# A change to a kernel

A Trainium2 kernel in raw Bass. Each change is traced through the code before it is run; then its result is given, and at the end why.

## The inputs

From the reference program:

~~~python
kernel_name = 'mk_xattn_ffn_d2_seqx_r4_843b65'
~~~

The reference program's inputs, by name, type and shape:

~~~text
x: float32 [2, 512, 256]
ctx_1024: float32 [2, 1024, 256]
fside_Bx16xSxS2_0: float32 [2, 16, 512, 1024]
fside_SxS2_0: float32 [512, 1024]
mask_1x1xSxS2_bk1: bool [1, 1, 512, 1024]
mask_BxS2_bf0: bool [2, 1024]
L0_xattn_Wq: float32 [256, 256]
L0_xattn_bq: float32 [256]
L0_xattn_Wk: float32 [256, 256]
L0_xattn_bk: float32 [256]
L0_xattn_Wv: float32 [256, 256]
L0_xattn_bv: float32 [256]
L0_xattn_Wo: float32 [256, 256]
L0_xattn_bo: float32 [256]
L0_ffn_router_w: float32 [256, 8]
L0_ffn_w0_kernel: float32 [8, 256, 1368]
L0_ffn_w1_kernel: float32 [8, 256, 1368]
L0_ffn_wo_kernel: float32 [8, 1368, 256]
L1_xattn_Wq: float32 [256, 256]
L1_xattn_bq: float32 [256]
L1_xattn_Wk: float32 [256, 256]
L1_xattn_bk: float32 [256]
L1_xattn_Wv: float32 [256, 256]
L1_xattn_bv: float32 [256]
L1_xattn_Wo: float32 [256, 256]
L1_xattn_bo: float32 [256]
L1_ffn_conf_w: float32 [8, 256]
L1_ffn_conf_b: float32 [8]
L1_ffn_gate_w: float32 [8, 1024, 256]
L1_ffn_up_w: float32 [8, 1024, 256]
L1_ffn_down_w: float32 [8, 256, 1024]
L1_ffn_wealth: float32 [8]
~~~

## The kernel

This version passes the check below. Parts that the changes do not touch are left out, as marked.

~~~python
from contextlib import ExitStack, contextmanager
import concourse.bass as bass
from concourse import mybir
F32 = mybir.dt.float32
BF16 = mybir.dt.bfloat16
U8 = mybir.dt.uint8
U32 = mybir.dt.uint32
I32 = mybir.dt.int32
ALU = mybir.AluOpType
ACT = mybir.ActivationFunctionType
AX = mybir.AxisListType
P = 128
B, SQ, SK, D = 2, 512, 1024, 256
# ... lines 14 to 40 left out
class Prog:
# ... lines 42 to 56 left out
    def sb(self, ctx, name, shape, dt):
        return ctx.enter_context(self.nc.sbuf_tensor(name, shape, dt))
# ... lines 59 to 61 left out
        both = self.V[0][:].rearrange("p k h d -> p (k h d)").rearrange("p (i t n) -> p i t n", i=2, t=DT)
# ... lines 63 to 72 left out
    def banks(self, ctx, name, n):
        return ctx.enter_context(self.nc.psum_tensor(name, [P, n, 512], F32))
def identities(pr, pool, zero, done):
    nc = pr.nc
    nc.gpsimd.memset(pr.ident[:], 0.0).then_inc(zero, 1)
# ... lines 78 to 80 left out
    nc.gpsimd.affine_select(out=pr.ident[:], in_=pr.ident[:], compare_op=ALU.not_equal, fill=1.0,
# ... lines 82 to 85 left out
    nc.gpsimd.tensor_copy(pr.ident_bf[:], pr.ident[:]).then_inc(done, 1)
    for p in range(3):
        blk = slice(32 * p, 32 * p + 32)
        pool.wait_ge(done, 3 + p)
        nc.gpsimd.tensor_copy(pr.ident3[blk], pr.ident[blk, blk]).then_inc(done, 1)
    pool.wait_ge(done, 6)
def passed(eng, step):
    eng.sem_inc(step, 1)
class RowPass:
    def __init__(self, pr, c, l, m, tag):
        self.pr, self.l, self.m = pr, l, m
        self.junk = pr.sb(c, f"junk{tag}", [P, 2, 512], F32)
        self.ps = pr.banks(c, f"s_ps{tag}", 2)
        self.ready, self.done = pr.sem(f"s_ready{tag}"), pr.sem(f"mx_done{tag}")
        self.step = pr.sem(f"row_step{tag}")
    def scores(self, pe, jobs):
        for u, j in jobs:
# ... lines 103 to 105 left out
            pe.matmul(self.ps[:, j % 2], stack(self.pr.Q[b], MROW, i % 2, h, slice(qt * P, (qt + 1) * P)),
                      stack(self.pr.K[b], MROW, i % 2, h, slice(half * 512, (half + 1) * 512)),
                      start=True, stop=True).then_inc(self.ready, 1)
    def maxima(self, dve, jobs):
        mx = self.m.mx
        for u, j in jobs:
# ... lines 112 to 119 left out
            self.pr.nc.vector.tensor_tensor_reduce(out=self.junk[:, j % 2], in0=self.ps[:, j % 2],
# ... lines 121 to 124 left out
    after = [(u, j) for u in range(1, NU) for j in range(32)]
# ... lines 126 to 137 left out
class RowRing:
    BANKS = 3
    def __init__(self, pr, c, l, m, first, plan):
        self.pr, self.l, self.m, self.first = pr, l, m, first
        self.junk = pr.sb(c, f"junk{l}", [P, self.BANKS, 512], F32)
        self.ps = pr.banks(c, f"s_ps{l}", self.BANKS)
# ... lines 144 to 147 left out
        if first == 0:
            order += [("job", 0, j) for j in range(26)] + [("turn", 0, 0)]
            order += [("job", 0, j) for j in range(26, 32)] + [("turn", 0, 1)]
        for u in range(NU):
            for kt in range(KT):
                order += [("job", *x) for x in plan[u, kt][:3]]
                if u + 1 < NU and kt in TURN_AT:
                    order.append(("turn", u + 1, TURN_AT.index(kt)))
# ... lines 156 to 167 left out
    def scores(self, pe, jobs):
        for u, j in jobs:
# ... lines 170 to 172 left out
            pe.matmul(self.ps[:, self.bank("job", u, j)],
# ... lines 174 to 176 left out
    def maxima(self, dve, jobs):
        mx = self.m.mx
        for u, j in jobs:
# ... lines 180 to 186 left out
            self.pr.nc.vector.tensor_tensor_reduce(out=self.junk[:, self.bank("job", u, j)],
                                                   in0=self.ps[:, self.bank("job", u, j)],
# ... lines 189 to 200 left out
    def turn(self, pe, u, c2):
        pe.wait_ge(self.cut_done, (u - self.first) * 2 + c2 + 1)
        self.free(pe, "turn", u, c2)
        out = self.ps[:, self.bank("turn", u, c2)].bitcast(BF16)
        for q in range(2 * QT):
            mm = pe.transpose(out[STACK:ROWS, q * P:(q + 1) * P], self.m.mpart[:, c2, q], self.pr.ident_bf[:])
        mm.then_inc(self.turned, 1)
    def write(self, act, u, c2):
# ... lines 209 to 211 left out
        self.pr.nc.scalar.activation(rows.rearrange("p o h q -> p (o h q)"),
                                     self.ps[:, self.bank("turn", u, c2)].bitcast(BF16)[STACK:ROWS],
# ... lines 214 to 229 left out
class FirstMax:
    def __init__(self, pr, c, m):
        self.pr, self.m = pr, m
        self.ps = c.enter_context(pr.nc.psum_tensor("m_ps_first", [P, 1024], BF16))
# ... lines 234 to 241 left out
    def turn(self, pe, c2):
        pe.wait_ge(self.cut_done, c2 + 1)
        if c2:
            pe.wait_ge(self.row_done, 1)
        for q in range(2 * QT):
            mm = pe.transpose(self.ps[STACK:ROWS, q * P:(q + 1) * P], self.m.mpart[:, c2, q], self.pr.ident_bf[:])
        mm.then_inc(self.turned, 1)
    def write(self, act, c2):
        act.wait_ge(self.turned, c2 + 1)
        self.pr.nc.scalar.activation(self.pr.Q[0][STACK:ROWS, 0, 2 * c2:2 * c2 + 2].rearrange("p h q -> p (h q)"),
                                     self.ps[STACK:ROWS, :], ACT.Copy).then_inc(self.row_done, 1)
def opening(pr, m):
    nc, t = pr.nc, pr.t
    with pr.stage() as c:
# ... lines 256 to 273 left out
        row = RowPass(pr, c, 0, m, "_first")
        top = FirstMax(pr, c, m)
        top_f32 = top.ps[:].bitcast(F32)
        turned_w = pr.sb(c, "ahead_turned", [P, 2, 512], F32)
        ahead = RouterAhead(pr, c, 0, m, turned_w, row.ps[:, 0], top_f32[:, 64:72], top_f32)
# ... lines 279 to 285 left out
        s_rstd, s_y, s_tr, s_yT = (pr.sem(f"an0_{x}") for x in ("rstd_done", "y", "tr", "yT"))
        ready, hi_done, rest_done = pr.sem("kq_ready"), pr.sem("kq_hi_done"), pr.sem("kq_rest_done")
# ... lines 288 to 307 left out
        with nc.Block() as block:
            @block.sync
            def _(sp):
# ... lines 311 to 317 left out
                tokens(1)
                sp.wait_ge(const_done, 2)
                for b in range(B):
                    sp.dma_start(pr.K[b][STACK:ROWS].rearrange("p s h k -> p (s h) k"),
                                 const[:].unsqueeze(1).broadcast_to([4, 2 * HG, SK])).then_inc(const_in, 16)
                    sp.dma_start(pr.Q[b][PADROW:PADROW + 1].rearrange("p s h q -> p (s h) q"),
                                 const[1:2, 0:SQ].unsqueeze(1).broadcast_to([1, 2 * HG, SQ])).then_inc(const_in, 16)
                sp.wait_ge(ctx_in[1], 16)
                sp.dma_start(wv[:], t["wvT0"].rearrange("(t p) n -> p t n", p=P)).then_inc(wv_in, 16)
                sp.dma_start(m.bv[:], t["bv0"].partition_broadcast(P)).then_inc(wv_in, 16)
                sp.dma_start(mrow[:], t["mask"].rearrange("(t p) k -> p t k", p=P)).then_inc(m_in, 16)
                sp.dma_start(mcol[:], t["maskT"].rearrange("(t p) k -> p t k", p=P)).then_inc(m_in, 16)
                ahead.load_router(sp)
                def split_done(n):
                    sp.wait_ge(hi_done, n + 1)
                    sp.wait_ge(mid_done, n + 1)
                    sp.wait_ge(lo_done, n + 1)
                def k_out_of(i, b, last):
                    split_done(last)
                    keys_out(pr, sp, 0, [k_parts[:, p] for p in range(3)], k_out[i][b], i, b)
                def q_out_of(i, b, last):
# ... lines 339 to 350 stand in the diff
                k_stack(pr, sp, 0, 0, 1)
                sp.wait_ge(m.q_out[0][1], 48)
                q_stack(pr, sp, 0, 0, 1)
                for b in range(B):
                    k_out_of(1, b, 4)
                    q_out_of(1, b, 5)
                for b in range(B):
                    for i in (2, 3):
                        q_out_of(i, b, 6 + b)
                for b in range(B):
                    for i in (2, 3):
                        k_out_of(i, b, 9 + 2 * b)
                for i in range(NG):
                    for b in range(B):
                        sp.wait_ge(k_out[i][b], 48)
                        sp.wait_ge(m.q_out[i][b], 48)
            @block.gpsimd
            def _(pool):
                g = nc.gpsimd
                identities(pr, pool, id_zero, id_done)
                g.memset(const[:], 1.0).then_inc(const_done, 1)
                pool.wait_ge(const_done, 1)
                g.memset(const[0:1], 0.0).then_inc(const_done, 1)
                pool.wait_ge(wq_in, 48)
                g.tensor_scalar(bq[:], bq[:], 0.25, None, ALU.mult).then_inc(wq_done, 1)
                g.tensor_scalar(by_inner(wq[:]), by_head(wq_raw), 0.25, None, ALU.mult).then_inc(wq_done, 1)
                top.fill(pool)
                for b in range(B):
                    g.memset(pr.V[b][:], 1.0)
                def low(n):
                    if n < NA:
                        pool.wait_ge(rest_done, n + 1)
                    pool.wait_ge(mid_done, n + 1)
# ... lines 384 to 390 stand in the diff
                       allow_small_or_imprecise_dtypes=True)
                g.iota(pr.place[:], pattern=[[1, CAP]], base=0, channel_multiplier=0,
                       allow_small_or_imprecise_dtypes=True)
                for n in range(NA, NC):
                    pool.wait_ge(full_done, n - NA + 1)
                    pool.wait_ge(hi_done, n + 1)
                    pool.wait_ge(lo_done, n - 2)
                    g.tensor_tensor(rest[:, n % 3], full[:, n % 2], part(n, 0), ALU.subtract).then_inc(drest_done, 1)
                    if n > NA:
                        low(n - 1)
                    if n == NA + 2:
                        top.cut(pool, row, 0)
                low(NC - 1)
                pool.wait_ge(v_kept, NV // 2 - OWN)
                g.tensor_tensor(m.vals[:, OWN:NV // 2], m.vals[:, OWN:NV // 2],
                                m.bv[:].unsqueeze(1).broadcast_to([P, NV // 2 - OWN, D]), ALU.add).then_inc(v_sum, 1)
                top.cut(pool, row, 1)
                pool.wait_ge(v_sum, 1)
                ahead.finish(pool, 2)
            @block.tensor
            def _(pe):
                def cell(n, ks=range(DT)):
                    kind, dt, ch = cells[n]
                    w, src = (wk, ctxT) if kind == "k" else (wq, pr.yT)
                    for k in ks:
                        if k == 0:
# ... lines 417 to 424 left out
                            elif n >= NA + 3:
                                pe.wait_ge(full_done, n - 2 - NA)
                                pe.wait_ge(hi_done, n - 2)
# ... lines 428 to 431 left out
                def turn(half):
                    for j in range(2):
                        pe.wait_ge(s_y, 4 * half + 2 * j + 2)
                        if half:
                            pe.wait_ge(s_yT, j + 1)
                        for i in range(2):
                            for k in range(DT):
                                mm = pe.transpose(v_ps[:, j, (k * 2 + i) * P:(k * 2 + i + 1) * P],
                                                  pr.y[:, 4 * half + 2 * j + i, k * P:(k + 1) * P], pr.ident[:])
                        mm.then_inc(s_tr, 1)
# ... lines 442 to 448 left out
                    for k in range(DT):
                        mm = pe.matmul(v_ps[:, n % 2, 0:D], ctxT[:, k, n * P:(n + 1) * P], wv[:, k],
                                       start=(k == 0), stop=(k == DT - 1))
                    mm.then_inc(v_ready, 1)
                pe.wait_ge(id_done, 1)
                for n in range(24):
                    pe.transpose(kq_ps[:, 2, 0:P], pr.ident[:], pr.ident[:])
                cell(0)
                turn(0)
                cell(1)
                cell(2)
                turn(1)
                cell(3)
                cell(4)
                cell(5)
                cell(6)
                cell(7)
                pe.wait_ge(wv_in, 32)
                value(0)
                value(1)
                pe.wait_ge(id_zero, 3)
# ... lines 470 to 475 stand in the diff
                pe.wait_ge(ahead.wn_done, 1)
                pe.wait_ge(pr.load[0][0], 16 * N_DMA)
                for r in range(NC - NA):
                    jobs = jobs_of(r)
                    row.scores(pe, jobs[:2])
                    cell(NA + r, (0,))
                    row.scores(pe, jobs[2:4])
# ... lines 483 to 490 stand in the diff
                    value(2 * OWN + 2 * r)
                    row.scores(pe, jobs[1:])
                    value(2 * OWN + 2 * r + 1)
                    if r == 1:
                        top.turn(pe, 0)
                pe.wait_ge(pr.load[0][1], 16 * N_DMA)
                row.scores(pe, NEXT[:3])
                pe.wait_ge(hi_done, NA + 2)
                pe.wait_ge(full_done, 2)
                ahead.old_part(pe, range(4, 8), kq_ps[:, 0])
                top.turn(pe, 1)
                row.scores(pe, NEXT[3:])
                pe.wait_ge(full_done, 3)
                for n in range(2):
                    pe.matmul(kq_ps[:, 1, 0:D], pr.ident[:], ctxT[:, 0, 0:D], start=True, stop=True)
            @block.scalar
            def _(act):
                a = nc.scalar
                act.dma_start(wk_raw, t["wkT0"].rearrange("(t p) n -> p t n", p=P)).then_inc(wk_in, 16)
                bias_in(act, bk, t["bk0"], wk_in)
                for i in range(4):
# ... lines 512 to 517 stand in the diff
                    a.activation(root[:, h], var[:, h], ACT.Sqrt).then_inc(s_root, 1)
                def turned_out(j):
                    act.wait_ge(s_tr, j + 1)
                    a.activation(pr.yT[:, :, 2 * j * P:2 * (j + 1) * P],
                                 v_ps[:, j % 2].rearrange("p (k n) -> p k n", k=DT), ACT.Copy).then_inc(s_yT, 1)
                def high(n):
                    act.wait_ge(ready, n + 1)
                    if cells[n][0] == "q":
                        act.wait_ge(wq_done, 1)
                    a.activation(part(n, 0), kq_ps[:, n % 3], ACT.Identity, bias=bias(n)).then_inc(hi_done, 1)
                def whole(n):
                    if n >= NA + 2:
                        act.wait_ge(drest_done, n - NA - 1)
                    a.activation(full[:, n % 2], kq_ps[:, n % 3], ACT.Identity, bias=bias(n)).then_inc(full_done, 1)
                def middle(n):
                    if n < NA:
                        act.wait_ge(rest_done, n + 1)
                    else:
                        act.wait_ge(drest_done, n - NA + 1)
                    a.activation(part(n, 1), rest[:, n % 3], ACT.Copy).then_inc(mid_done, 1)
                act.wait_ge(wk_in, 48)
                a.activation(by_inner(wk[:]), by_head(wk_raw), ACT.Copy).then_inc(wk_done, 1)
# ... lines 540 to 561 left out
                ahead.keep_scalar(act)
# ... lines 563 to 568 left out
                for n in range(NA, NC):
# ... lines 570 to 574 left out
                    if n == NA + 2:
                        ahead.store_new(act)
                        ahead.store_old(act, range(0, 4), ahead.out_ps, 1)
# ... lines 578 to 584 left out
                ahead.store_old(act, range(4, 8), kq_ps[:, 0], 2)
                top.write(act, 1)
            @block.vector
            def _(dve):
# ... lines 589 to 616 left out
                def remainder(n):
                    dve.wait_ge(hi_done, n + 1)
# ... lines 619 to 638 left out
                ahead.centre(dve)
# ... lines 640 to 643 left out
                    value_out(n)
                for r in range(8):
                    row.maxima(dve, jobs_of(r))
                row.maxima(dve, NEXT)
class RouterAhead:
    def __init__(self, pr, c, l, m, junk, turn_ps, sum_ps, out_ps):
        self.pr, self.l, self.m = pr, l, m
        self.wo_T, self.bo_T = junk[:, 0], junk[:, 1, 0:DT * P]
        self.turn_ps, self.sum_ps, self.out_ps = turn_ps, sum_ps, out_ps
        self.bo_col = pr.sb(c, f"bo_col{l}", [P, DT], F32)
        self.out = pr.sb(c, f"ahead{l}", [P, 96], F32)
        self.std = pr.sb(c, f"std_old{l}", [P, NT], F32)
        self.rw_in, self.wt_in, self.bc_in = (pr.sem(f"{x}{l}") for x in ("rw_in", "wt_in", "bc_in"))
        self.sum_ready, self.wt_ready = pr.sem(f"rsum_{l}"), pr.sem(f"wt_ready{l}")
        self.old_ready, self.new_ready = pr.sem(f"ahead_old{l}"), pr.sem(f"ahead_new{l}")
        self.wc_done, self.wn_done, self.bn_done = (pr.sem(f"{x}{l}") for x in ("wc_done", "wn_done", "bn_done"))
        self.out_done, self.fin = pr.sem(f"ahead_out{l}"), pr.sem(f"ahead_fin{l}")
    def load_router(self, eng):
        t = self.pr.t
        eng.dma_start(self.pr.rw[:], t[("router", "confT")[self.l]].rearrange("(t p) e -> p t e", p=P)
                      ).then_inc(self.rw_in, 16)
# ... lines 665 to 670 stand in the diff
        pe.wait_ge(self.rw_in, 16)
        for k in range(DT):
            mm = pe.matmul(self.sum_ps, self.pr.ones[:], self.pr.rw[:, k], start=(k == 0), stop=(k == DT - 1))
        mm.then_inc(self.sum_ready, 1)
    def turn(self, pe):
        pe.wait_ge(self.wt_in, 16)
        for k in range(DT):
            for n in range(DT):
                mm = pe.transpose(self.turn_ps[:, (k * DT + n) * P:(k * DT + n + 1) * P],
                                  self.m.wo[:, k, n * P:(n + 1) * P], self.pr.ident[:])
        mm.then_inc(self.wt_ready, 1)
    def old_part(self, pe, tiles, ps):
        pr = self.pr
        pe.wait_ge(self.wc_done, 1)
        for g in tiles:
            for k in range(DT):
                mm = pe.matmul(ps[:, g * 8:(g + 1) * 8], pr.yT[:, k, g * P:(g + 1) * P], pr.wc[:, k],
                               start=(k == 0), stop=(k == DT - 1))
        mm.then_inc(self.old_ready, 1)
    def new_part(self, pe):
        pr = self.pr
        pe.wait_ge(self.wn_done, 1)
        for k in range(DT):
            for n in range(DT):
                pe.matmul(self.out_ps[:, 72 + 8 * k:80 + 8 * k], self.wo_T[:, (k * DT + n) * P:(k * DT + n + 1) * P],
                          pr.wc[:, n], start=(n == 0), stop=(n == DT - 1))
        pe.wait_ge(self.bn_done, DT)
        for n in range(DT):
            mm = pe.matmul(self.out_ps[:, 88:96], self.bo_T[:, n * P:(n + 1) * P], pr.wc[:, n],
                           start=(n == 0), stop=(n == DT - 1))
        mm.then_inc(self.new_ready, 1)
# ... lines 702 to 704 left out
        self.pr.nc.vector.scalar_tensor_tensor(out=self.pr.wc[:], in0=self.sum_ps.unsqueeze(1).broadcast_to([P, DT, 8]),
                                               scalar=-1.0 / D, in1=self.pr.rw[:],
                                               op0=ALU.mult, op1=ALU.add).then_inc(self.wc_done, 1)
    def keep(self, dve):
        dve.wait_ge(self.wt_ready, 1)
        self.pr.nc.vector.tensor_copy(self.wo_T, self.turn_ps).then_inc(self.wn_done, 1)
# ... lines 711 to 713 left out
    def spread(self, pool):
        pool.wait_ge(self.bc_in, 16 * DT)
        for n in range(DT):
            self.pr.nc.gpsimd.tensor_scalar(self.bo_T[:, n * P:(n + 1) * P], self.pr.ones[:], self.bo_col[:, n:n + 1],
                                            None, ALU.mult).then_inc(self.bn_done, 1)
    def store_old(self, act, tiles, ps, n):
        act.wait_ge(self.old_ready, n)
        at = slice(tiles[0] * 8, (tiles[-1] + 1) * 8)
        self.pr.nc.scalar.activation(self.out[:, at], ps[:, at], ACT.Copy).then_inc(self.out_done, 1)
# ... lines 723 to 740 left out
class NormSteps:
    def __init__(self, pr, c, tag):
        self.pr, self.tag = pr, tag
# ... lines 744 to 748 left out
        self.s_mv, self.s_rstd = (pr.sem(f"{tag}_{x}") for x in ("mv", "rstd"))
        self.s_y, self.s_tr, self.s_yT = (pr.sem(f"{tag}_{x}") for x in ("y", "tr", "yT"))
    def vector(self, dve):
        nc, pr = self.pr.nc, self.pr
# ... lines 753 to 758 left out
        nc, pr = self.pr.nc, self.pr
# ... lines 760 to 766 left out
        nc, pr = self.pr.nc, self.pr
# ... lines 768 to 780 left out
        nc, pr = self.pr.nc, self.pr
# ... lines 782 to 789 left out
    def tensor(self, pe, ps, use=None):
        for j in range(NT // 2):
# ... lines 792 to 794 left out
            for i in range(2):
                for k in range(DT):
                    mm = pe.transpose(ps[:, j % 2, (k * 2 + i) * P:(k * 2 + i + 1) * P],
                                      self.pr.y[:, 2 * j + i, k * P:(k + 1) * P], self.pr.ident[:])
# ... lines 799 to 803 left out
    def scalar(self, act, ps, between=None):
# ... lines 805 to 808 left out
        for j in range(NT // 2):
            act.wait_ge(self.s_tr, j + 1)
            self.pr.nc.scalar.activation(self.pr.yT[:, :, 2 * j * P:2 * (j + 1) * P],
                                         ps[:, j % 2].rearrange("p (k n) -> p k n", k=DT),
# ... lines 813 to 817 left out
def bias_in(eng, dst, src, done):
    for i in range(2):
        at = slice(i * HG * DH, (i + 1) * HG * DH)
        eng.dma_start(dst[at], src[at].rearrange("(h d) t -> d h t", h=HG)).then_inc(done, 16)
# ... lines 822 to 835 left out
def keys_out(pr, eng, l, parts, done, i, b):
    dst = scratch(pr, "k_scr", l, i, b, SK)
    at = i % 2 * HG * DH
    for p in range(3):
        eng.dma_start(dst[:, p], parts[p][at:at + HG * DH, i // 2, b * SK:(b + 1) * SK]).then_inc(done, 16)
# ... lines 841 to 845 left out
class Queries:
    CH = TOK // 512
    NQ = DT * CH
    def __init__(self, pr, c, m, prob, tps, qps):
        self.pr, self.m, self.tps, self.qps = pr, m, tps, qps
# ... lines 851 to 853 left out
        flat = prob[:].rearrange("p i h q -> p (i h q)")
        self.wq_raw, self.wq = (flat[:, i * 512:(i + 1) * 512].rearrange("p (t n) -> p t n", t=DT) for i in range(2))
        self.full, self.rest = (flat[:, i * 1024:(i + 1) * 1024].rearrange("p (i n) -> p i n", i=2) for i in (1, 2))
        self.padin = flat[0:B, 3072:3072 + SK // 4].bitcast(U8)
        self.padbf = flat[0:B, 3584:3584 + SK // 2].bitcast(BF16)
        self.w_in, self.p_in, self.wq_done = (pr.sem(x) for x in ("wq_in1", "p_in1", "wq_done1"))
        self.b4, self.ready, self.full_done, self.hi_done = (pr.sem(f"{x}1") for x in ("bq4_", "q_ready", "q_full_", "q_hi"))
        self.rest_done, self.mid_done, self.lo_done, self.s_pad = (
            pr.sem(f"{x}1") for x in ("q_rest_", "q_mid", "q_lo", "s_pad"))
    def part(self, n, p):
        dt, ch = divmod(n, self.CH)
        return self.m.q_parts[:, p, dt, ch * 512:(ch + 1) * 512]
    def send(self, sp, i, b):
        n = i // 2 * self.CH + b
        sp.wait_ge(self.hi_done, n + 1)
        sp.wait_ge(self.mid_done, n + 1)
        sp.wait_ge(self.lo_done, n + 1)
        queries_out(self.pr, sp, 1, self.m, i, b)
    def sync(self, sp, ahead):
        pr, m, t = self.pr, self.m, self.pr.t
        sp.dma_start(self.wq_raw, t["wqT1"].rearrange("(t p) n -> p t n", p=P)).then_inc(self.w_in, 16)
# ... lines 875 to 881 stand in the diff
        sp.dma_start(m.bv[:], t["bv1"].partition_broadcast(P)).then_inc(m.ctx_in, 16)
        sp.wait_ge(self.s_pad, 1)
# ... lines 884 to 889 stand in the diff
            q_stack(pr, sp, 1, 0, b)
        for part in range(3):
            sp.dma_start(m.bias3[32 * part:32 * part + 32], t["mask_scr"][part]
                         .rearrange("(j r) k q -> r j (k q)", r=32)).then_inc(m.bias3_in, 16)
        for i in range(1, NG):
            for b in range(B):
                self.send(sp, i, b)
    def pool(self, pool):
        self.norm.pool(pool)
        pool.wait_ge(self.w_in, 48)
        self.pr.nc.gpsimd.tensor_copy(by_inner(self.wq), by_head(self.wq_raw)).then_inc(self.wq_done, 1)
    def tensor(self, pe, ahead):
        self.norm.tensor(pe, self.tps)
        pe.wait_ge(self.wq_done, 1)
        for n in range(self.NQ):
            dt, ch = divmod(n, self.CH)
            pe.wait_ge(self.norm.s_yT, NT // 4 * (ch + 1))
            for k in range(DT):
                mm = pe.matmul(self.qps[:, n], self.wq[:, k, dt * P:(dt + 1) * P],
                               self.pr.yT[:, k, ch * 512:(ch + 1) * 512], start=(k == 0), stop=(k == DT - 1))
# ... lines 910 to 916 stand in the diff
            act.wait_ge(self.rest_done, n + 1)
            a.activation(self.part(n, 1), self.rest[:, n % 2], ACT.Copy).then_inc(self.mid_done, 1)
        def pad_rows():
            act.wait_ge(self.p_in, 16)
            a.activation(self.padbf, self.padin, ACT.Copy, scale=-BIG).then_inc(self.s_pad, 1)
        self.norm.scalar(act, self.tps, pad_rows)
        act.wait_ge(self.w_in, 48)
        a.activation(self.bq4[:], self.bq[:], ACT.Copy, scale=0.25).then_inc(self.b4, 1)
        act.wait_ge(self.b4, 1)
        for n in range(self.NQ):
            dt = n // self.CH
            act.wait_ge(self.ready, n + 1)
            if n >= 2:
                act.wait_ge(self.rest_done, n - 1)
            a.activation(self.full[:, n % 2], self.qps[:, n], ACT.Identity, bias=self.bq4[:, dt:dt + 1],
                         scale=0.25).then_inc(self.full_done, 1)
            a.activation(self.part(n, 0), self.qps[:, n], ACT.Identity, bias=self.bq4[:, dt:dt + 1],
                         scale=0.25).then_inc(self.hi_done, 1)
            if n >= 1:
                middle(n - 1)
        middle(self.NQ - 1)
    def vector(self, dve, ahead):
        v = self.pr.nc.vector
        def low(n):
            dve.wait_ge(self.mid_done, n + 1)
            v.tensor_tensor(self.part(n, 2), self.rest[:, n % 2], self.part(n, 1), ALU.subtract).then_inc(self.lo_done, 1)
        self.norm.vector(dve)
        for n in range(self.NQ):
            dve.wait_ge(self.full_done, n + 1)
            dve.wait_ge(self.hi_done, n + 1)
            if n >= 2:
                dve.wait_ge(self.lo_done, n - 1)
            v.tensor_tensor(self.rest[:, n % 2], self.full[:, n % 2], self.part(n, 0),
                            ALU.subtract).then_inc(self.rest_done, 1)
            if n >= 1:
# ... lines 952 to 959 stand in the diff
    nc, t = pr.nc, pr.t
    with pr.stage() as c:
        K, Q, V, load = pr.K, pr.Q, pr.V, pr.load[l]
        prob = pr.sb(c, f"prob{l}", [P, 2, HG, SQ], F32)
        mx = m.mx
        plan = row_plan(EARLY if l == 0 else 0)
        row = RowRing(pr, c, l, m, 1 - l, plan)
        st_ps = pr.banks(c, f"st_ps{l}", 4)
        o_ps = pr.banks(c, f"o_ps{l}", 1)
        x_bias = pr.sem(f"x_bias{l}")
        st_ready, exp_done, pv_done = (pr.sem(f"{x}{l}") for x in ("st_ready", "exp_done", "pv_done"))
        pool_step, sp_step = (pr.sem(f"{x}_step{l}") for x in ("pool", "sp"))
        evac_done, v_copied = (pr.sem(f"{x}{l}") for x in ("evac_done", "v_copied"))
        v_ready, v_read, v_sum = (pr.sem(f"{x}{l}") for x in ("v1_ready", "v1_read", "v1_sum"))
        if l == 1:
            ask = Queries(pr, c, m, prob, row.ps, st_ps)
            ahead = RouterAhead(pr, c, 1, m, row.junk, row.ps[:, 2], o_ps[:, 0, 64:72], o_ps[:, 0])
        if l == 0:
            cols = pr.sb(c, "mask1_cols", [P, KT, SQ], F32)
            cparts = pr.sb(c, "mask1_parts", [P, 3, KT, SQ], BF16)
            cols_in, cut_step, cut_done, cut_out = (pr.sem(x) for x in ("cols_in", "cut_step", "cut_done", "cut_out"))
        with nc.Block() as block:
            @block.sync
            def _(sp):
                if l == 1:
                    ask.sync(sp, ahead)
# ... lines 986 to 1012 left out
            def _(pool):
# ... lines 1014 to 1039 left out
                if l == 1:
                    ask.pool(pool)
                    row.fill(pool)
                    ahead.spread(pool)
# ... lines 1044 to 1056 left out
                    pool.wait_ge(ask.norm.s_rstd, 5)
                    ahead.deviation(pool, ask.norm.var, ask.norm.rstd)
                    ahead.finish(pool, 1)
# ... lines 1060 to 1082 left out
            def _(pe):
                pe.sem_inc(pv_done, 2)
                def head_scores(u, kt, h):
# ... lines 1086 to 1090 left out
                    pe.matmul(st_ps[:, h], stack(K[b], ROWS, i % 2, h, slice(kt * P, (kt + 1) * P)),
                              stack(Q[b], ROWS, i % 2, h, slice(0, SQ)), start=True, stop=False)
                def head_bias(kt, h):
                    if l == 0:
                        mm = pe.matmul(st_ps[:, h], pr.ident_bf[:], m.bias_hi[:, kt], start=False, stop=True)
                    else:
                        for j in range(4):
                            mm = pe.matmul(st_ps[32 * j:32 * j + 32, h], pr.ident3[:], m.bias3[:, j, kt],
# ... lines 1099 to 1102 left out
                    pe.wait_ge(exp_done, u * 16 + 2 * kt + 4)
                    if kt == 0:
                        pe.wait_ge(evac_done, u + 2)
                        pe.wait_ge(v_copied, u + 1)
                    for h in range(HG):
                        mm = pe.matmul(o_ps[32 * h:32 * h + 32, 0], V[u % B][:, kt, h], prob[:, kt % 2, h],
                                       start=(kt == 0), stop=(kt == KT - 1))
                    mm.then_inc(pv_done, 1)
                def value(n):
                    if n >= 4:
                        pe.wait_ge(v_read, n - 3)
                    else:
                        pe.wait_ge(ask.hi_done, n + 1)
                    for k in range(DT):
                        mm = pe.matmul(st_ps[:, n % 4, 0:D], m.ctx[:, k, n * P:(n + 1) * P], m.wv[:, k],
                                       start=(k == 0), stop=(k == DT - 1))
                    mm.then_inc(v_ready, 1)
                def stay_warm(n):
                    for _ in range(n):
                        pe.matmul(o_ps[:, 0, 0:D], pr.ident[:], pr.yT[:, 0, 0:D], start=True, stop=True)
                if l == 1:
# ... lines 1124 to 1132 stand in the diff
                    pe.sem_inc(row.ready, 32 + len(plan[-1, 0]))
                    pe.wait_ge(load[1], 16 * N_DMA)
                else:
                    pe.wait_ge(m.pad_in, 16 * B)
                    pe.wait_ge(m.ctx_in, 48)
                    for n in range(B * KT):
                        row.scores(pe, [(0, 2 * n), (0, 2 * n + 1)])
                        value(n)
                        if n == 12:
                            row.turn(pe, 0, 0)
                    pe.wait_ge(ahead.out_done, 3)
                    stay_warm(4)
                    row.turn(pe, 0, 1)
                    pe.wait_ge(load[1], 16 * N_DMA)
                    pe.wait_ge(m.bias3_in, 48)
                    pe.wait_ge(v_read, B * KT)
                def step(u, kt):
                    jobs = plan[u, kt]
                    for v, j in jobs:
                        if j == 0:
                            pe.wait_ge(load[v % B], (v // B + 1) * (16 * N_DMA))
                    if l == 0:
                        head_scores(u, kt, 0)
# ... lines 1156 to 1175 left out
                    if u + 1 < NU and kt in TURN_AT:
                        row.turn(pe, u + 1, TURN_AT.index(kt))
# ... lines 1178 to 1185 left out
            def _(act):
                act.sem_inc(exp_done, 2)
                act.sem_inc(evac_done, 2)
                if l == 1:
                    ask.scalar(act)
                    nc.scalar.activation(m.warm[:], pr.desc[:], ACT.Exp)
                    ahead.store_new(act)
                    ahead.store_old(act, range(NT), ahead.out_ps, 1)
                    for n in range(B * KT):
                        act.wait_ge(v_ready, n + 1)
                        nc.scalar.activation(m.vals[:, n], st_ps[:, n % 4, 0:D], ACT.Copy).then_inc(v_read, 1)
# ... lines 1197 to 1199 left out
                    act.wait_ge(ask.lo_done, ask.NQ)
# ... lines 1201 to 1204 left out
                for u in range(NU):
                    for kt in range(KT):
                        for hp in range(2):
# ... lines 1208 to 1210 left out
                            nc.scalar.activation(prob[:, kt % 2, 2 * hp:2 * hp + 2], st_ps[:, 2 * hp:2 * hp + 2],
# ... lines 1212 to 1218 left out
            def _(dve):
                if l == 0:
                    dve.sem_inc(row.done, 32 + len(plan[-1, 0]))
                else:
                    ask.vector(dve, ahead)
# ... lines 1224 to 1228 left out
def project(pr, c, l, m):
# ... lines 1230 to 1240 left out
    with nc.Block() as block:
        if l == 1:
            @block.sync
            def _(sp):
# ... lines 1245 to 1250 left out
        def _(pe):
            def to_tokens(i):
# ... lines 1253 to 1255 left out
                for g in range(NG):
                    mm = pe.transpose(o_ps[:, i % 3, g * P:(g + 1) * P], m.out[:, g, b, q * P:(q + 1) * P], pr.ident[:])
                mm.then_inc(o_ready, 1)
            def back(i):
# ... lines 1260 to 1262 left out
                for k in range(DT):
                    mm = pe.transpose(t_ps[:, i % 2, k * P:(k + 1) * P], o[:, i % 2, k * P:(k + 1) * P], pr.ident[:])
# ... lines 1265 to 1283 left out
        def _(act):
# ... lines 1285 to 1297 left out
        def _(dve):
# ... lines 1299 to 1358 left out
def moe_capacity(pr):
# ... lines 1360 to 1363 left out
    with pr.stage() as c:
# ... lines 1365 to 1389 left out
        ec = [pr.y, pr.yT[:].rearrange("p t n -> p (t n)").rearrange("p (g m) -> p g m", g=NT)]
# ... lines 1391 to 1408 left out
        with nc.Block() as block:
            @block.sync
            def _(sp):
# ... lines 1412 to 1438 left out
            def _(pool):
# ... lines 1440 to 1460 left out
            def _(pe):
# ... lines 1462 to 1473 left out
                def turn_shares(j):
# ... lines 1475 to 1477 left out
                    for i in range(2):
                        for h in range(2):
                            mm = pe.transpose(tps[:, j % 2, (h * 2 + i) * P:(h * 2 + i + 1) * P],
                                              comb[:, 2 * j + i, 4 * h:4 * h + 4].rearrange("p e c -> p (e c)"),
                                              pr.ident[:])
# ... lines 1483 to 1513 left out
                for g in range(NT):
                    r, at = divmod(g, 4)
                    mm = pe.matmul(rps[CAP * at:CAP * at + CAP, r * P:(r + 1) * P], comb[:, g, E0 - 1], pr.ident[:],
# ... lines 1517 to 1555 left out
            def _(act):
# ... lines 1557 to 1583 left out
            def _(dve):
# ... lines 1585 to 1667 left out
def moe_top2(pr):
    nc, t = pr.nc, pr.t
    with pr.stage() as c:
# ... lines 1671 to 1700 left out
        both = lambda name: pr.sb(c, name, [P, 2, NT, E1], F32)
# ... lines 1702 to 1729 left out
        row_share = pr.sb(c, "row_share", [P, 2, 1], F32)
        gu_ps = pr.banks(c, "gu_ps", 4)
        xt_ps = pr.banks(c, "xt_ps", 1)
        y_ps = pr.banks(c, "y2_ps", 1)
        rps, ips = gu_ps[:, 3], y_ps[:, 0]
        xg_in = [pr.sem(f"xg_in{s}") for s in range(2)]
        y_sent = [pr.sem(f"y_sent{s}") for s in range(2)]
        xt_ready, xT_done = (pr.sem(x) for x in ("xt_ready", "xT_done"))
        g_ready, u_ready, silu_done, prod_done = (pr.sem(x) for x in ("g_ready", "u_ready", "silu_done", "prod_done"))
        y_ready, y_copied = (pr.sem(x) for x in ("y2_ready", "y2_copied"))
        rs_in = [pr.sem(f"rs_in{s}") for s in range(2)]
        OWN = 13
        def all_sent(eng):
            eng.wait_ge(y_sent[0], 16 * (TILES - TILES // 2))
            eng.wait_ge(y_sent[1], 16 * (TILES // 2))
        with nc.Block() as block:
            @block.sync
            def _(sp):
                sp.dma_start(cb[:], t["conf_b"].partition_broadcast(P)).then_inc(c_in, 16)
                sp.dma_start(wealth[:], t["wealth"].partition_broadcast(P)).then_inc(c_in, 16)
                load_gate(sp, 0, 0)
# ... lines 1751 to 1756 stand in the diff
                for T in range(1, TILES):
# ... lines 1758 to 1766 stand in the diff
                all_sent(sp)
            @block.gpsimd
            def _(pool):
                g = nc.gpsimd
                loose = dict(allow_small_or_imprecise_dtypes=True)
                g.iota(part_line[:], pattern=[[P, TOK // P]], base=0, channel_multiplier=0,
                       **loose).then_inc(iota_done, 1)
                g.iota(line[:], pattern=[[1, P]], base=0, channel_multiplier=0, **loose).then_inc(iota_done, 1)
                g.iota(high[:], pattern=[[1, NT]], base=0, channel_multiplier=0, **loose).then_inc(iota_done, 1)
                g.iota(low_t[:], pattern=[[0, NT]], base=0, channel_multiplier=1, **loose).then_inc(iota_done, 1)
                g.iota(dump[:], pattern=[[0, 1]], base=TOK, channel_multiplier=1, **loose).then_inc(iota_done, 1)
                g.iota(below[:], pattern=[[1, E1], [-1, E1]], base=0, channel_multiplier=0,
                       **loose).then_inc(fill_done, 1)
                g.memset(chosen[:, NT], 0.0).then_inc(fill_done, 1)
                g.tensor_copy(lower_bf[:], pr.lower[:]).then_inc(fill_done, 1)
                g.tensor_copy(ones_bf[:], pr.ones[:]).then_inc(fill_done, 1)
                pool.wait_ge(fill_done, 1)
                g.tensor_scalar(sooner[:], below[:], 0.0, None, ALU.is_gt).then_inc(fill_done, 1)
                pool.wait_ge(spot_done, 1)
                pool.wait_ge(iota_done, 5)
                for n in range(OWN - NT, NT):
# ... lines 1788 to 1791 left out
                def fetch(T):
                    if T >= 2:
                        pool.wait_ge(xt_ready, T - 1)
                    pool.indirect_dma_start(out=xg[:, T % 2], out_offset=None, in_=t["y_scr"],
                                            in_offset=bass.IndirectOffsetOnAxis(ap=rows[:, T:T + 1], axis=0),
                                            bounds_check=TOK - 1).then_inc(xg_in[T % 2], 16)
# ... lines 1798 to 1815 left out
                                            oob_is_err=False, compute_op=ALU.add).then_inc(y_sent[T % 2], 16)
                fetch(0)
                fetch(1)
                fetch_share(0)
                fetch_share(1)
                for T in range(TILES):
                    if T + 2 < TILES:
                        fetch(T + 2)
                    deliver(T)
                    if T + 2 < TILES:
                        fetch_share(T + 2)
            @block.tensor
            def _(pe):
                def stay_warm(n):
                    for _ in range(n):
                        pe.transpose(xt_ps[:, 0, 0:P], pr.ident[:], pr.ident[:])
                stay_warm(44)
                pe.wait_ge(fill_done, 4)
                pe.wait_ge(c_done, 1)
                flat = chosen[:].rearrange("p g e -> p (g e)")
                pe.matmul(rps[:, 0:(NT + 1) * E1], lower_bf[:], flat, start=True, stop=False)
                for far in range(1, NT + 1):
# ... lines 1838 to 1843 stand in the diff
                        pe.wait_ge(own_row, 1)
                    elif n >= OWN:
                        pe.wait_ge(row_done, n - OWN + 1)
                    mm = pe.matmul(ips[:, 0:3 * TILES], hot_row[:, n],
# ... lines 1848 to 1854 stand in the diff
                        mm = pe.transpose(xt_ps[:, 0, k * P:(k + 1) * P], xg[:, T % 2, k * P:(k + 1) * P], pr.ident[:])
                    mm.then_inc(xt_ready, 1)
                def up(T, w, bank, h, done):
                    for j in range(4):
                        for k in range(DT):
                            mm = pe.matmul(gu_ps[:, bank, j * P:(j + 1) * P],
                                           w[:, T % NS, k, (4 * h + j) * P:(4 * h + j + 1) * P],
                                           xgT[:, T % 2, k], start=(k == 0), stop=(k == DT - 1))
                    mm.then_inc(done, 1)
                def down(T, h):
                    pe.wait_ge(prod_done, 2 * T + h + 1)
                    if h == 0 and T:
                        pe.wait_ge(y_copied, T)
                    for j in range(4):
                        mm = pe.matmul(y_ps[:, 0, 0:D], prod[:, h, j * P:(j + 1) * P],
                                       wd[:, T % NS, 4 * h + j],
                                       start=(h == 0 and j == 0), stop=(h == 1 and j == 3))
                    if h == 1:
                        mm.then_inc(y_ready, 1)
                def begin(T):
                    pe.wait_ge(w_in[T % NS], T // NS * 48 + 48)
                    pe.wait_ge(xT_done, T + 1)
# ... lines 1877 to 1894 left out
            def _(act):
# ... lines 1896 to 1918 left out
            def _(dve):
# ... lines 1920 to 2023 left out
def main_program(nc, t):
    with ExitStack() as ctx:
        pr = Prog(nc, t)
        pr.x = pr.sb(ctx, "x_tok", [P, NT, D], F32)
        pr.y = pr.sb(ctx, "y_tok", [P, NT, D], F32)
        pr.stats = pr.sb(ctx, "x_stats", [P, NT, 6], F32)
        pr.yT = pr.sb(ctx, "y_T", [P, DT, TOK], F32)
        pr.ident = pr.sb(ctx, "ident", [P, P], F32)
        pr.ident_bf = pr.sb(ctx, "ident_bf", [P, P], BF16)
        pr.ident3 = pr.sb(ctx, "ident3", [3 * 32, 32], BF16)
        pr.rw = pr.sb(ctx, "router", [P, DT, 8], F32)
        pr.wc = pr.sb(ctx, "router_centred", [P, DT, 8], F32)
        pr.xw = pr.sb(ctx, "logits_old", [P, NT, 8], F32)
        pr.lw = pr.sb(ctx, "logits_add", [P, NT, 8], F32)
        pr.late_bk = pr.sb(ctx, "late_bk", [P, DT], F32)
        pr.x_saved = pr.sem("x_saved")
        pr.late_in, pr.late_out = pr.sem("late_in"), pr.sem("late_out")
        pr.load = [[pr.sem(f"kq_in{l}{b}") for b in range(B)] for l in range(2)]
        pr.lower = pr.sb(ctx, "lower", [P, P], F32)
        pr.ones = pr.sb(ctx, "ones", [P, P], F32)
        pr.desc = pr.sb(ctx, "desc", [P, 8], F32)
        pr.place = pr.sb(ctx, "place", [P, CAP], F32)
# ... lines 2046 to 2056 left out
    T = lambda x: np.ascontiguousarray(np.swapaxes(x, -1, -2))
# ... lines 2058 to 2102 left out
~~~

## The check

Each version is built for the chip and then run in the instruction-level simulator with its race detector on. The run must end, and the outputs must be finite and agree with the reference within bounds. A version can fail by a data race, a semaphore race, a deadlock, NaN or inf, wrong values, a read of memory that it has not written, or a refusal by the build. The simulator fills memory that was never written with NaN and refuses most reads of bytes that still belong to an earlier tile. The race detector takes semaphore waits and drains, with what follows from them, as order. Queue order serves between TensorE's matmuls and transposes, except in the row-tile case below; on another engine it does not order a compute instruction's write after an earlier compute instruction's read, whatever the distance. It also counts as data races, when nothing orders them, two engines on one PSUM bank and 32-partition quadrant, reads included; two matmuls from different row tiles of one tiling mode into one bank and quadrant; and two Pool instructions in which different Q7 cores both read or both write the same 16 partitions, the cores being counted from each operand's start partition. A wait on an engine's compute instruction covers its earlier compute instructions. Most reads of SBUF or PSUM bytes last written under another tensor's name are refused, padding included.

## Change 1, to the kernel above

~~~diff
--- before.py
+++ after.py
@@ -339,12 +339,12 @@
                     split_done(last)
                     queries_out(pr, sp, 0, m, i, b)
                 k_out_of(0, 0, 1)
+                ahead.load_output(sp)
                 q_out_of(0, 0, 2)
                 sp.wait_ge(k_out[0][0], 48)
                 k_stack(pr, sp, 0, 0, 0)
                 sp.wait_ge(m.q_out[0][0], 48)
                 q_stack(pr, sp, 0, 0, 0)
-                ahead.load_output(sp)
                 k_out_of(0, 1, 4)
                 q_out_of(0, 1, 5)
                 sp.wait_ge(k_out[0][1], 48)
@@ -384,7 +384,8 @@
                     g.tensor_tensor(part(n, 2), rest[:, n % 3], part(n, 1), ALU.subtract).then_inc(lo_done, 1)
                 for n in range(NA):
                     low(n)
-                ahead.spread(pool)
+                    if n == 2:
+                        ahead.spread(pool)
                 pool.wait_ge(s_rstd, 10)
                 ahead.deviation(pool, var, rstd)
                 g.iota(pr.desc[:], pattern=[[-1, 8]], base=8, channel_multiplier=0,
@@ -470,6 +471,7 @@
                 ahead.total(pe)
                 ahead.turn(pe)
                 ahead.old_part(pe, range(0, 4), ahead.out_ps)
+                ahead.new_part(pe)
                 value(2)
                 value(3)
                 pe.wait_ge(const_in, 16 * 2 * B)
@@ -483,8 +485,6 @@
                     cell(NA + r, (1,))
                     row.scores(pe, jobs[4:])
                     value(OWN + r)
-                    if r == 1:
-                        ahead.new_part(pe)
                 for r in range(4):
                     jobs = jobs_of(4 + r)
                     row.scores(pe, jobs[:1])
@@ -512,6 +512,7 @@
                     cols = slice(i * 512, (i + 1) * 512)
                     act.dma_start(ctxT[:, :, cols],
                                   t["ctxT"][:, cols].rearrange("(t p) n -> p t n", p=P)).then_inc(ctx_in[i], 16)
+                ahead.load_bias(act)
                 def deviation(half):
                     act.wait_ge(s_var, half + 1)
                     h = slice(half * NT // 2, (half + 1) * NT // 2)
@@ -665,6 +666,8 @@
     def load_output(self, eng):
         t = self.pr.t
         eng.dma_start(self.m.wo[:, :, 0:D], t[f"woT{self.l}"].rearrange("(t p) n -> p t n", p=P)).then_inc(self.wt_in, 16)
+    def load_bias(self, eng):
+        t = self.pr.t
         for k in range(DT):
             eng.dma_start(self.bo_col[:, k:k + 1], t[f"bo{self.l}"][k * P:(k + 1) * P].unsqueeze(1)).then_inc(self.bc_in, 16)
     def total(self, pe):
@@ -875,7 +878,6 @@
         bias_in(sp, self.bq, t["bq1"], self.w_in)
         sp.dma_start(self.padin.bitcast(U32), t["pad"]).then_inc(self.p_in, 16)
         ahead.load_router(sp)
-        ahead.load_output(sp)
         sp.dma_start(m.bias_rows[:], t["amask"].rearrange("(t p) k -> p t k", p=P)).then_inc(m.rows_in, 16)
         sp.dma_start(m.ctx, t["ctxT"].rearrange("(t p) n -> p t n", p=P)).then_inc(m.ctx_in, 16)
         sp.dma_start(m.wv[:], t["wvT1"].rearrange("(t p) n -> p t n", p=P)).then_inc(m.ctx_in, 16)
@@ -884,6 +886,8 @@
         for b in range(B):
             sp.dma_start(pr.K[b][PADROW:PADROW + 1].rearrange("p s h k -> p (s h) k"),
                          self.padbf[b:b + 1].unsqueeze(1).broadcast_to([1, 2 * HG, SK])).then_inc(m.pad_in, 16)
+        ahead.load_output(sp)
+        ahead.load_bias(sp)
         for b in range(B):
             self.send(sp, 0, b)
             sp.wait_ge(m.q_out[0][b], 48)
@@ -910,7 +914,6 @@
             mm.then_inc(self.ready, 1)
             if n == 1:
                 ahead.total(pe)
-                ahead.turn(pe)
     def scalar(self, act):
         a = self.pr.nc.scalar
         def middle(n):
@@ -952,8 +955,8 @@
                 low(n - 1)
             if n == 1:
                 ahead.centre(dve)
-                ahead.keep(dve)
         low(self.NQ - 1)
+        ahead.keep(dve)
 class Mem:
     pass
 def attend(pr, l, m):
@@ -1124,9 +1127,11 @@
                     stay_warm(8)
                     ask.tensor(pe, ahead)
                     ahead.old_part(pe, range(NT), ahead.out_ps)
-                    ahead.new_part(pe)
+                    ahead.turn(pe)
                     pe.wait_ge(ask.norm.s_yT, NT // 2)
-                    for _ in range(3):
+                    for n in range(5):
+                        if n == 2:
+                            ahead.new_part(pe)
                         pe.matmul(row.ps[:, 2, 0:D], pr.ident[:], pr.yT[:, 0, 0:D], start=True, stop=True)
                 pe.wait_ge(load[0], 16 * N_DMA)
                 if l == 0:
@@ -1751,6 +1756,8 @@
                 load_up(sp, 0, 0)
                 sp.wait_ge(y_out, 16)
                 load_down(sp, 0, 0)
+                for s in range(2):
+                    sp.wait_ge(xg_in[s], 16)
                 sp.wait_ge(share_done, 1)
                 sp.dma_start(shares.rearrange("(t p k) -> p t k", p=P, k=2), share[:]).then_inc(share_out, 16)
                 sp.wait_ge(table_done, 1)
@@ -1758,9 +1765,6 @@
                     e = sp.value_load(table[0:1, T:T + 1], min_val=0, max_val=E1 - 1)
                     if T >= NS:
                         sp.wait_ge(y_ready, T - NS + 1)
-                    if T == 1:
-                        for s in range(2):
-                            sp.wait_ge(xg_in[s], 16)
                     load_gate(sp, e, T % NS)
                     load_up(sp, e, T % NS)
                     load_down(sp, e, T % NS)
@@ -1838,6 +1842,7 @@
                     mm = pe.matmul(rps[:, far * E1:(NT + 1) * E1], ones_bf[:], flat[:, 0:(NT + 1 - far) * E1],
                                    start=False, stop=(far == NT))
                 mm.then_inc(r_ready, 1)
+                stay_warm(22)
                 pe.wait_ge(tok_done, 4)
                 for n in range(2 * NT):
                     if n == 0:
@@ -1848,7 +1853,7 @@
                                    hot_token[:, n].rearrange("p o t -> p (o t)"),
                                    start=(n == 0), stop=(n == 2 * NT - 1))
                 mm.then_inc(i_ready, 1)
-                stay_warm(20)
+                stay_warm(40)
                 def turn_x(T):
                     pe.wait_ge(xg_in[T % 2], T // 2 * 16 + 16)
                     for k in range(DT):
~~~

### Trace

1. Hunks in order.
- Opening sync: `ahead.load_output(sp)` moves ahead of `q_out_of(0, 0, 2)`. It touches `m.wo` and `wt_in`.
- Opening gpsimd: `spread` runs inside the `low` loop at n == 2. It touches `bo_col`, `bo_T`, `bc_in` and `bn_done`.
- Opening tensor: `new_part` moves from r == 1 to just after `old_part(range(0, 4))`. It touches top_f32 columns 72 to 96 and waits on `wn_done` and `bn_done`.
- Opening scalar: `load_bias(act)` queues the `bo_col` DMAs. `load_output` is split, and `load_bias` takes the `bc_in` half.
- `Queries.sync`: `load_output` and `load_bias` move after the `pad_in` DMAs.
- `Queries.tensor`: `ahead.turn(pe)` is removed.
- `Queries.vector`: `keep` moves after `low(self.NQ - 1)`.
- attend tensor, l == 1: `turn` takes the place of `new_part`. The warm loop goes from 3 to 5 trips, with `new_part` inside at n == 2, on `row.ps` bank 2.
- moe_top2 sync: the `xg_in` waits move before the `share_done` wait. moe_top2 tensor: more `stay_warm` on `xt_ps`.

2. Opening, `bo_col`. Do both DT bias DMAs still happen once per layer? `load_output` now stops after the `wt_in` DMA, and `load_bias` has the loop `for k in range(DT)` with `then_inc(self.bc_in, 16)`. Layer 0 calls it from act, layer 1 from sp. `spread` waits `16 * DT` = 32, the total of both increments, so no partial count can meet it. Each layer's `ahead` has its own semaphores by the `{l}` in their names.

3. Opening, can `spread` at n == 2 block the pool? It waits only for two DMAs issued by act near the start, before act waits on the pool in the printed lines. `low(2)` needs `rest_done` 3 and `mid_done` 3, produced from cells that PE issues before `new_part`. The pool therefore reaches `spread` without `new_part`. It writes `bo_T`, which is `junk[:, 1, 0:256]`, a part of `turned_w`. In `opening` the printed code gives `turned_w` no other user, while `keep_scalar` writes `junk[:, 0]`.

4. Opening, `new_part` early. It waits `wn_done` 1 (`keep_scalar` on the scalar queue) and `bn_done` 2 (step 3). The context line `pe.wait_ge(ahead.wn_done, 1)` already stood a little later, after `value(2)` and `value(3)`. Whether scalar reaches `keep_scalar` without those two values rests on left-out lines, so that point stays open. In PSUM, `old_part` writes columns 0 to 32 of `out_ps`, `total` 64 to 72 and `new_part` 72 to 96, all on PE in queue order. The reader `store_new` waits on act at n == NA + 2. `centre` reads 64:72 in that bank, and `old_part` waits `wc_done` before writing, so the collision with that read is closed by `pe.wait_ge(self.wc_done, 1)`.

5. Layer 1, which bank does `turn` write? `ahead = RouterAhead(pr, c, 1, m, row.junk, row.ps[:, 2], o_ps[:, 0, 64:72], o_ps[:, 0])` gives `turn_ps = row.ps[:, 2]`. The four transposes fill its columns 0 to 512, and the last increments `wt_ready` to 1. The norm's transposes use `ps[:, j % 2]`, so banks 0 and 1, and do not touch bank 2.

6. Layer 1, who reads the bank and when? `keep` is `dve.wait_ge(self.wt_ready, 1)`, then `tensor_copy(self.wo_T, self.turn_ps).then_inc(self.wn_done, 1)`: a VectorE read of all 512 columns of bank 2, over all four quadrants.

7. The new PE sequence by hand is `old_part`, `turn` (bank 2, `wt_ready` = 1), `pe.wait_ge(ask.norm.s_yT, NT // 2)`, then the loop.
- n = 0: `pe.matmul(row.ps[:, 2, 0:D], pr.ident[:], pr.yT[:, 0, 0:D], start=True, stop=True)` writes bank 2, columns 0 to 256.
- n = 1: the same write again.
- n = 2: `new_part` starts with `pe.wait_ge(self.wn_done, 1)`, and then the third warm matmul follows.
- n = 3, 4: the same write.
Does anything make n = 0 and n = 1 wait for `keep`? The only wait between `turn` and them is `s_yT` >= NT // 2. With NT = TOK / P = 8 and CH = 2, `ask.tensor` has already waited `NT // 4 * (ch + 1)` = 4 for ch = 1, so that wait is spent. It also counts scalar copies of the norm, which come before `turn` and say nothing of `keep`. `wn_done` is first waited for inside `new_part`, two matmuls too late.

8. Could `keep` be ordered before the warm matmuls by another path? `keep` needs `wt_ready`, which the last transpose of `turn` raises, so it cannot precede `turn`. PE then has no wait on any vector semaphore raised after `keep`. In the previous order the warm matmuls followed `new_part`, and `wn_done` held them; that cover is gone for n = 0 and 1. The accesses are a PE write and a VectorE read on the same bytes and the same bank and quadrants. The Trainium skill's PSUM page states that two engines on one bank and quadrant raise a collision and must be guarded by a semaphore. On value grounds too, columns 0 to 256 of the turned weights may be replaced by yT data before the copy, which would spoil `wo_T`.

9. Layer 1, remaining parts. `keep` after `low(NQ - 1)` needs `mid_done`, made by scalar without PE's later work, so no cycle appears there. `m.wo` is loaded behind the `s_pad` wait, which scalar raises during the norm, and `turn` waits `wt_in`. The third to fifth warm matmuls come after `wn_done`, so they are ordered.

10. moe_top2. Sync waits `xg_in[s]` >= 16 before storing `shares`. `fetch(0)` and `fetch(1)` stand before `fetch_share(0)` on pool, so they do not visibly need `share_out`; the pool code before them is partly omitted. `fetch(2)` needs `xt_ready` 1, which follows `xg_in[0]` 16, so the count is not ambiguous. The extra `stay_warm` calls write `xt_ps` from PE alone, before the first `turn_x`.

11. Weighing: the one definite fault is in attend for layer 1, where two warm matmuls overwrite `row.ps[:, 2]` while `keep` is free to read it. It holds on every schedule as an unordered pair, and the race detector would report it before wrong values are compared. The omitted scalar lines of the opening leave a smaller chance of a hang earlier. Forecast: a data race on bank 2 of `row.ps`.

Verdict before the run: it fails with a data race (chance of passing: 3 in 100).

### Result

The version failed with a data race.

~~~text
PsumBankConflict: PSUM bank conflict (core 0): DVE READ(s_ps1) and the earlier PE WRITE(s_ps1) both use PSUM bank 2, partitions 0-31, and nothing orders them: the earlier instruction is PE instruction #2009 and engine DVE is only synchronized with PE instructions through #2007.
Prior Instruction I-5588 :  PE Matmult out=[dt.float32@s_ps1_set+1024:[[1536, 128], [1, 256]]] in=[dt.float32@y_T_set:[[2048, 128], [1, 256]], dt.float32@ident_set:[[128, 128], [1, 128]]] start_tensor_calc=True stop_tensor_calc=True tile_size=(128, 128) tile_position=(0, 0) 
Current Instruction I-8599 : DVE TensorCopy wait:S[wt_ready1]>=1 out=[dt.float32@junk1_set:[[1536, 128], [1, 512]]] in=[dt.float32@s_ps1_set+1024:[[1536, 128], [1, 512]]]  update:S[wn_done1]++1
~~~

## Trying a fix

Steps 7 and 8 found this fault. PE instruction #2009, a warm matmul into `s_ps1` bank 2, is unordered with the `keep` copy, which waits `wt_ready1` and is synchronized with PE only through #2007. The warm matmuls need a bank that no reader still holds.

~~~diff
--- before.py
+++ after.py
@@ -1133,5 +1133,5 @@
                         if n == 2:
                             ahead.new_part(pe)
-                        pe.matmul(row.ps[:, 2, 0:D], pr.ident[:], pr.yT[:, 0, 0:D], start=True, stop=True)
+                        pe.matmul(row.ps[:, 0, 0:D], pr.ident[:], pr.yT[:, 0, 0:D], start=True, stop=True)
                 pe.wait_ge(load[0], 16 * N_DMA)
                 if l == 0:
~~~

Bank 0 was last read by the norm's scalar copies, and `s_yT` at NT // 2 = 4 covers all of them before the loop. `keep` alone then reads bank 2, whose next PE write follows the `wn_done` wait in `new_part`. Later scores overwrite bank 0 in PE queue order. The remaining risk is a hidden fault in `moe_top2`, where the moved `xg_in` waits rest partly on left-out pool lines; it looks small. Chance of passing: 88 in 100.

The patched version passed the check.

The run confirms that bank 0 of `row.ps` is free for the five matmuls and that the hunks pass together, though not on a chip; no hunk was tested alone. The patch cures the fault, adds no wait and keeps the two warm matmuls ahead of `new_part` free to overlap `keep`. That `s_yT` counts the norm's copies out of bank 0 rests on a left-out increment, likely the one on the `activation` in `NormSteps.scalar`.

## Why change 1 failed

The deciding rule, in the check and on the Trainium skill's PSUM page: two engines on one bank and quadrant need an order. Before the change the wait for `wn_done` inside `new_part` protected these matmuls. A chip could be harmed, depending on timing: the page gives a collision error with wrong read data, and a PE write landing first replaces turned weights.

The trace in hindsight. Steps 5 to 8 decided it, and they hold. Step 4 left open whether scalar reaches `keep_scalar` in the opening, on omitted lines; the patched version keeps those hunks and passes the check, so no hang arises there in the simulator. The same pass covers the bias, pool and moe_top2 moves of steps 2, 3, 9 and 10, taken together. Step 8's spoiled `wo_T` was not run to its output; the checker stopped first.

To carry over. When a wait-bearing call moves later past writes to a PSUM bank, check that every access by another engine to the same bank and quadrant is still ordered against each of those writes.
